# A change to a kernel

A Trainium2 kernel in raw Bass. Each change is traced through the code before it is run; then its result is given, and at the end why.

## The inputs

From the reference program:

~~~python
kernel_name = 'mk_hybrid_d2_jaxref_r8_736aa7'
~~~

The reference program's inputs, by name, type and shape:

~~~text
L0_attn_a_x: float32 [8, 256, 128]
L0_attn_a_W_q: float32 [64, 128]
L0_attn_a_W_k: float32 [64, 128]
L0_attn_a_W_v: float32 [1024, 128]
L0_attn_a_W_nudge: float32 [16, 4, 4]
L0_attn_a_chamber_bonus: float32 [16, 16]
L0_attn_a_W_out: float32 [128, 1024]
L0_attn_a_simple_roots: float32 [4, 4]
L0_attn_b_Wq: float32 [128, 1024]
L0_attn_b_Wk: float32 [128, 512]
L0_attn_b_Wv: float32 [128, 512]
L0_attn_b_Wo: float32 [1024, 128]
L0_ffn_W1: float32 [8, 128, 512]
L0_ffn_b1: float32 [8, 512]
L0_ffn_W2: float32 [8, 512, 128]
L0_ffn_b2: float32 [8, 128]
L0_ffn_Wr: float32 [128, 8]
L0_ffn_br: float32 [8]
L1_attn_a_b: float32 [256, 256]
L1_attn_a_Wqkv: float32 [128, 384]
L1_attn_a_bqkv: float32 [384]
L1_attn_a_Wout: float32 [128, 128]
L1_attn_a_bout: float32 [128]
L1_attn_b_ln_w: float32 [128]
L1_attn_b_ln_b: float32 [128]
L1_attn_b_Wq: float32 [128, 128]
L1_attn_b_Wk: float32 [128, 128]
L1_attn_b_Wv: float32 [128, 256]
L1_attn_b_conv_q: float32 [128, 4]
L1_attn_b_conv_k: float32 [128, 4]
L1_attn_b_conv_v: float32 [256, 4]
L1_attn_b_Wb: float32 [128, 4]
L1_attn_b_Wa: float32 [128, 4]
L1_attn_b_A_log: float32 [4]
L1_attn_b_dt_bias: float32 [4]
L1_attn_b_Wg: float32 [128, 256]
L1_attn_b_norm_w: float32 [64]
L1_attn_b_Wo: float32 [256, 128]
L1_ffn_w_gate: float32 [352, 128]
L1_ffn_w_up: float32 [352, 128]
L1_ffn_w_down: float32 [128, 352]
~~~

## The kernel

This version passes the check below. Parts that the changes do not touch are left out, as marked.

~~~python
from contextlib import ExitStack
import numpy as np
import concourse.bass as bass
from concourse import mybir
from concourse.alu_op_type import AluOpType as ALU
F32 = mybir.dt.float32
BF16 = mybir.dt.bfloat16
I32 = mybir.dt.int32
U32 = mybir.dt.uint32
ACT = mybir.ActivationFunctionType
AX = mybir.AxisListType.X
P = 128
D = 128
B, T = 8, 256
NT = B * T // P
TB = T // P
# ... lines 17 to 20 left out
        self.engine, self.semaphore, self.count = engine, semaphore, 0
# ... lines 22 to 24 left out
    def settle(self):
        self.engine.wait_ge(self.semaphore, self.count)
# ... lines 27 to 32 left out
    def sb(self, name, shape, dt=F32):
        return self.ctx.enter_context(self.nc.sbuf_tensor(f"{self.name}_{name}", shape, dt))
# ... lines 35 to 44 left out
def rsqrt_refined(link, nc, r, root, x, tmp, last=None):
    link(nc.vector.reciprocal(r, root))
    link(nc.vector.tensor_tensor(tmp, r, r, ALU.mult))
    link(nc.vector.scalar_tensor_tensor(tmp, tmp, -0.5, x, ALU.mult, ALU.mult))
    link(nc.vector.scalar_tensor_tensor(r, tmp, 1.5, r, ALU.add, ALU.mult))
# ... lines 50 to 91 left out
def norm_block(nc, g, name, src, dst, dstT, gain=None, shift=None):
    GROUP = 4
# ... lines 94 to 101 left out
        chain, var_ready, rstd_ready, normed, turned, stored = map(
            s.sem, ("chain", "var_ready", "rstd_ready", "normed", "turned", "stored"))
# ... lines 104 to 149 left out
E_, F_ = 8, 512
# ... lines 151 to 181 left out
        chain, logits_ready, centred, exps_ready, onehot_ready, counts_ready = map(
            s.sem, ("chain", "logits_ready", "centred", "exps_ready", "onehot_ready", "counts_ready"))
# ... lines 184 to 239 left out
def experts_block(nc, g, r):
    with ExitStack() as ctx:
        s = Scope(nc, ctx, "moe" + r.tag)
        xs = s.sb("xs", [P, NS, D])
        GROUP = 4
        HB = 3
# ... lines 246 to 253 left out
        ps_t = s.ps("ps_t", [P, 2, F_])
# ... lines 255 to 284 left out
            def turn_in(k):
                if k >= 1:
                    pe.wait_ge(xT_ready, k)
                for j in range(k * GROUP, min((k + 1) * GROUP, NS)):
                    ins = nc.tensor.transpose(ps_x[:, j % GROUP * P:(j % GROUP + 1) * P], xs[:, j, :], g.ident[:])
                ins.then_inc(x_turned, 1)
# ... lines 291 to 371 left out
        r.gate = s.sb("gate", [P, NT])
# ... lines 373 to 376 left out
H_, DH, DV = 16, 4, 64
GR = 4
HG = H_ // GR
def chamber_prepare_block(nc, g, a):
    HD = H_ * DH
    with ExitStack() as ctx:
        s = Scope(nc, ctx, "chp")
        square = s.sb("square", [P, NT, 2 * HD])
        norm2 = s.sb("norm2", [P, NT * 2 * H_])
        root = s.sb("root", [P, NT * 2 * H_])
        rnorm = s.sb("rnorm", [P, NT * 2 * H_])
        newton = s.sb("newton", [P, NT * 2 * H_])
        qkT = s.sb("qkT", [P, NT, P])
        sig = s.sb("sig", [P, NT * H_, DH])
        cbd = s.sb("cbd", [P, H_, 8])
# ... lines 392 to 444 left out
        def _(dve):
            link = Chain(dve, chain)
            dve.wait_ge(g.loaded["L0a"], 16 * g.n_loads["L0a"])
            cb = g.cb[:].rearrange("p (h c) -> p h c", h=H_)
# ... lines 449 to 460 left out
            dve.wait_ge(rn_ready, 2)
# ... lines 462 to 464 left out
            link(nc.vector.tensor_scalar(norm2[:, 0:NT * H_], rnorm[:, 0:NT * H_], float(DH) ** -0.5, None, ALU.mult))
            link(nc.vector.tensor_tensor(a.qk[:, :, 0:HD].rearrange("p n (h d) -> p n h d", d=DH),
                                         pqv[:, :, 0:HD].rearrange("p n (h d) -> p n h d", d=DH),
                                         norm2[:, 0:NT * H_].rearrange("p (n h) -> p n h", n=NT).unsqueeze(3).to_broadcast([P, NT, H_, DH]),
# ... lines 469 to 482 stand in the diff
                link(nc.vector.tensor_tensor(dif[:, :, 0:w], dif[:, :, 0:w], sig[:, :, rbit:rbit + 1].to_broadcast([P, NT * H_, w]), ALU.mult))
                if rbit:
                    link(nc.vector.tensor_tensor(lerp[:, :, 0:w], lerp[:, :, 0:w], dif[:, :, 0:w], ALU.add))
            by_tile = lambda m: m[:, :, 0].rearrange("p (b j h) -> p b j h", b=B, j=TB)
# ... lines 487 to 496 left out
def chamber_attention_block(nc, g, a):
# ... lines 498 to 500 left out
    with ExitStack() as ctx:
        s = Scope(nc, ctx, "cha")
        SR = 3
        wide = s.sb("wide", [P, 2, 2, TB, H_, 32], BF16)
        wideT = s.sb("wideT", [P, 2, 2, HG, T], BF16)
        rest = s.sb("rest", [P, TB, 2 * H_ * DH])
        V = s.sb("V", [P, 2, TB, H_, DV + 1])
        pr = s.sb("pr", [P, SR, T + P])
        rden = s.sb("rden", [P, 2, TB, 2])
        o = s.sb("o", [P, 2, TB, H_ * DV])
        oT = s.sb("oT", [P, 8, T])
        ps_s = s.ps("ps_s", [P, SR, 512])
        o_banks = s.ps("ps_o", [P, 2, 512])
        ps_o = [o_banks[:, k, 0:TB * 2 * (DV + 1)].rearrange("p (j h v) -> p j h v", j=TB, h=2) for k in range(2)]
        ps_t = s.ps("ps_t", [P, 2, 512])
        ps_v = s.ps("ps_v", [P, 512])
        PAIRS = H_ // 2
        (zeroed, widened, w_turned, w_stored, v_ready, v_stored, scored, expd, masked, summed, o_ready,
         o_turned, o_stored, proj, added, chain, kept, split_ready) = map(s.sem, (
             "zeroed", "widened", "w_turned", "w_stored", "v_ready", "v_stored", "scored", "expd", "masked", "summed",
             "o_ready", "o_turned", "o_stored", "proj", "added", "chain", "kept", "split_ready"))
        block = ctx.enter_context(nc.Block())
        HD = H_ * DH
# ... lines 524 to 529 stand in the diff
            nc.gpsimd.memset(V[:, :, :, :, DV:DV + 1], 1.0).then_inc(kept, 1)
            pool.wait_ge(zeroed, 1)
            nc.gpsimd.memset(wide[:, :, 0, :, :, BONUS], 1.0).then_inc(zeroed, 1)
            nc.gpsimd.memset(wide[:, :, 1, :, :, MAXIMUM], 1.0).then_inc(zeroed, 1)
            pool.wait_ge(zeroed, 3)
            def widen(b):
                if b >= 2:
                    pool.wait_ge(w_turned, NW * (b - 1))
                bonus = a.bonus3[:].rearrange("p k (j b h) -> p j h k b", j=TB, b=B)
                negmax = a.negmax3[:].rearrange("p k (b j h) -> p j h k b", j=TB, b=B)
                nc.gpsimd.tensor_copy(wide[:, b % 2, 0, :, :, MAXIMUM], negmax[:, :, :, :, b]).then_inc(widened, 1)
                nc.gpsimd.tensor_copy(wide[:, b % 2, 1, :, :, BONUS], bonus[:, :, :, :, b]).then_inc(widened, 1)
            widen(0)
            widen(1)
            for b in range(B):
                for h in range(H_):
                    i = b * H_ + h
                    pool.wait_ge(expd, i + 1)
# ... lines 548 to 584 stand in the diff
                    pe.wait_ge(w_stored, NW * (b + 1))
                if i >= SR:
                    pe.wait_ge(expd, i - SR + 1)
                t, r = h // GR, slice(h % GR * 32, h % GR * 32 + 32)
                kT, qT = wideT[r, b % 2, 1, t, :], wideT[r, b % 2, 0, t, :]
                nc.tensor.matmul(ps_s[:, i % SR, 0:T], lhsT=kT[:, 0:P], rhs=qT[:, 0:T], start=True, stop=True)
                nc.tensor.matmul(ps_s[:, i % SR, T:T + P], lhsT=kT[:, P:T], rhs=qT[:, P:T], start=True, stop=True).then_inc(scored, 1)
            def values(b, h):
                i = b * H_ + h
                if h == 0:
                    pe.wait_ge(v_stored, NV * (b + 1))
                    pe.wait_ge(kept, 1)
                pe.wait_ge(masked, i + 1)
                k = i // 2
                if k >= 2 and h % 2 == 0:
                    pe.wait_ge(o_ready, k - 1)
                p = pr[:, i % SR, :]
                out = ps_o[k % 2][:, :, h % 2, :]
# ... lines 603 to 674 stand in the diff
            def split_qk(b):
                if b >= 2:
                    dve.wait_ge(w_turned, NW * (b - 1))
                t = slice(b * TB, b * TB + TB)
                rows = lambda qk, groups: wide[:, b % 2, qk, :, :, 0:6 * DH].rearrange("p j h (g d) -> p j h g d", d=DH)[:, :, :, groups, :]
                source = lambda m, qk: m[:, :, qk * HD:(qk + 1) * HD].rearrange("p j (h d) -> p j h d", d=DH)
                src = a.qk[:, t, :]
                for q_groups, k_groups in ((Q_HIGH, K_HIGH), (Q_MID, K_MID), (Q_LOW, K_LOW)):
# ... lines 683 to 692 left out
                    if q_groups != Q_LOW:
                        for qk, groups in enumerate((q_groups, k_groups)):
                            link.issue(nc.vector.tensor_tensor(source(rest[:], qk), source(src, qk), rows(qk, groups)[:, :, :, 0, :], ALU.subtract))
                        link.settle()
                        src = rest[:]
# ... lines 698 to 719 stand in the diff
        norm_block(nc, g, "chln", g.x, g.xn, g.xnT)
        a = type("Chamber", (), {})()
        a.qk = g.xn
        a.bonus = s.sb("bonus", [P, TB, B, H_])
# ... lines 724 to 728 left out
def attention_block(nc, g, tag, heads, kv_heads, causal, w):
    with ExitStack() as ctx:
# ... lines 731 to 733 left out
        VW = kv_heads * D
# ... lines 735 to 737 left out
        scale = float(D) ** -0.5
        NBUF = 2 if heads > 1 else 4
# ... lines 740 to 743 left out
        V = s.sb("V", [P, NBUF, TB, VW])
        pr = s.sb("pr", [P, SOFT, 2 * T])
        prT = s.sb("prT", [P, 2, 2 * T])
        oT = s.sb("oT", [P, 2, heads, T])
# ... lines 748 to 752 left out
        ps_v = s.ps("ps_v", [P, 512])
        ps_s = s.ps("ps_s", [P, 2, 512])
        ps_p = s.ps("ps_p", [P, 512])
        ps_o = s.ps("ps_o", [P, 2, 512])
# ... lines 757 to 769 left out
        def _(pe):
            pe.wait_ge(g.loaded[w.group], 16 * g.n_loads[w.group])
            def prepare(b, c):
                if c < BK:
                    i = b * BK + c
                    if i >= 2:
                        pe.wait_ge(rotated, i - 1)
                    for u in range(2 * c, min(2 * c + 2, NQK)):
                        ins = nc.tensor.matmul(ps_q[:, i % 2, u % 2 * T:(u % 2 + 1) * T], lhsT=w.qk[:, u * D:(u + 1) * D],
                                               rhs=g.xnT[:, b * T:(b + 1) * T], start=True, stop=True)
                    ins.then_inc(qk_made, 1)
                else:
                    j = c - BK
                    n = b * TB + j
                    if n:
                        pe.wait_ge(v_ready, n)
                    if b >= NBUF and j == 0:
                        pe.wait_ge(added, TB * (b - NBUF + 1))
                    nc.tensor.matmul(ps_v[:, 0:VW], lhsT=g.xnT[:, n * P:(n + 1) * P], rhs=w.v, start=True, stop=True).then_inc(v_made, 1)
            def scores(i):
                b, h = divmod(i, heads)
                if h == 0:
                    pe.wait_ge(qk_ready, BK * (b + 1))
                if i >= 2:
                    pe.wait_ge(expd, i - 1)
                k = heads + h * kv_heads // heads
                for j in range(TB):
                    out = ps_s[:, i % 2, span(j)]
                    ins = nc.tensor.matmul(out, lhsT=qkT[:, b % NBUF, h, j * P:(j + 1) * P],
                                           rhs=qkT[:, b % NBUF, k, 0:out.shape[1]], start=True, stop=not causal)
                    if causal:
                        ins = nc.tensor.matmul(ps_s[:, i % 2, span(j).stop - P:span(j).stop], lhsT=g.ident_b[:], rhs=g.mask_b[:],
                                               start=False, stop=True)
                ins.then_inc(scored, 1)
# ... lines 804 to 811 left out
            def values(i):
                b, h = divmod(i, heads)
                if h == 0:
                    pe.wait_ge(v_ready, TB * (b + 1))
                pe.wait_ge(pT_ready, i + 1)
                if i >= 2:
                    pe.wait_ge(oT_ready, i - 1)
                kv = h * kv_heads // heads
                v = [V[:, b % NBUF, j, kv * D:(kv + 1) * D] for j in range(TB)]
                nc.tensor.matmul(ps_o[:, i % 2, 0:T], lhsT=v[0], rhs=prT[:, i % 2, 0:T], start=True, stop=False)
                late = P if causal else 0
                nc.tensor.matmul(ps_o[:, i % 2, late:T], lhsT=v[1], rhs=prT[:, i % 2, T:T + T - late],
                                 start=False, stop=True).then_inc(summed, 1)
            def project(b):
                pe.wait_ge(oT_ready, heads * (b + 1))
                pe.wait_ge(v_ready, TB * min(b + NBUF, B))
                for j in range(TB):
                    if b or j:
                        pe.wait_ge(added, TB * b + j)
                    for h in range(heads):
                        ins = nc.tensor.matmul(ps_v[:, 0:D], lhsT=oT[:, b % 2, h, j * P:(j + 1) * P], rhs=w.o[:, h * D:(h + 1) * D],
                                               start=(h == 0), stop=(h == heads - 1))
                    ins.then_inc(proj, 1)
# ... lines 835 to 968 left out
QB = 16
# ... lines 970 to 973 left out
    dve_link(nc.vector.tensor_reduce(amax, src, AX, ALU.max, apply_absolute_value=True))
# ... lines 975 to 984 left out
def ffn_weights_block(nc, g):
    W = 6 * P + IP
# ... lines 987 to 992 left out
        scale = s.sb("scale", [P, W // QB])
        inv = s.sb("inv", [P, W // QB])
        tp = s.ps("tp", [P, 3, 512])
        cleared, loaded, chain, quantised, turned = map(s.sem, ("cleared", "loaded", "chain", "quantised", "turned"))
# ... lines 997 to 1031 left out
def ffn_block(nc, g, tag):
    with ExitStack() as ctx:
        s = Scope(nc, ctx, "ff" + tag)
        NB = D // QB
        HB = IP // QB
        GROUP = 4
        NG = NT // GROUP
        GB = GROUP * NB
        LAG = 4
# ... lines 1041 to 1050 left out
        scale = s.sb("scale", [P, LAG, HB])
# ... lines 1052 to 1059 left out
        ps_g = s.ps("ps_g", [P, 2, 512])
        ps_u = s.ps("ps_u", [P, 2, 512])
        ps_t = s.ps("ps_t", [P, 512])
# ... lines 1063 to 1097 left out
        def _(pe):
            def turn_in(k):
                pe.wait_ge(xq_ready, k + 1)
                if k:
                    pe.wait_ge(x_stored, k)
                for m in range(GROUP):
                    ins = nc.tensor.transpose(ps_x[:, m * P:(m + 1) * P], xunit[:, k, m * P:(m + 1) * P], g.ident[:])
                ins.then_inc(x_turned, 1)
# ... lines 1106 to 1120 left out
            def project(n):
                pe.wait_ge(h_stored, n + 1)
                if n >= 2:
                    pe.wait_ge(added, n - 1)
                for c in range(IC):
                    ins = nc.tensor.matmul(ps_y[:, n % 2, 0:D], lhsT=hqT[:, n % 2, c, :], rhs=g.wdT[:, c, :], start=(c == 0), stop=(c == IC - 1))
                ins.then_inc(down, 1)
# ... lines 1128 to 1237 left out
DH_, HK_, HV_ = 4, 32, 64
KC = 4
VC = DH_ * HV_
def delta_project_block(nc, g, d):
    with ExitStack() as ctx:
        s = Scope(nc, ctx, "dlp")
        CH = 4
# ... lines 1245 to 1251 stand in the diff
        zeroed, chain, made, stored, convolved, turned, kept, gate_made, gate_kept = map(s.sem, (
            "zeroed", "chain", "made", "stored", "convolved", "turned", "kept", "gate_made", "gate_kept"))
        block = ctx.enter_context(nc.Block())
        @block.gpsimd
        def _(pool):
            nc.gpsimd.memset(padded[:], 0.0).then_inc(zeroed, 1)
# ... lines 1258 to 1320 stand in the diff
    with ExitStack() as ctx:
        s = Scope(nc, ctx, "dld")
        NH = NT * DH_
# ... lines 1324 to 1328 left out
        poly = s.sb("poly", [P, NT, DH_])
        rate = s.sb("rate", [P, DH_])
# ... lines 1331 to 1345 stand in the diff
        def _(act):
            act.wait_ge(g.loaded["L1b"], 16 * g.n_loads["L1b"])
            nc.scalar.activation(rate[:], d.A_log[:], ACT.Exp).then_inc(rate_ready, 1)
            act.wait_ge(abs_ready, 1)
            nc.scalar.activation(u[:], az[:], ACT.Exp, scale=-1.0).then_inc(exp_ready, 1)
            for m, src in enumerate((d.q, d.k)):
# ... lines 1352 to 1364 stand in the diff
            nc.tensor.transpose(ps_a[0:NH, 0:P], decay[:].rearrange("p n h -> p (n h)"), g.ident[:]).then_inc(turned, 1)
            pe.wait_ge(pT_ready, 1)
            nc.tensor.transpose(ps_p[:, 0:NH], pT[:], g.ident[0:NH, 0:NH]).then_inc(p_turned, 1)
        @block.sync
        def _(sp):
            sp.wait_ge(row_ready, 1)
            sp.dma_start(g.decay_rows.rearrange("(a b) -> a b", b=P), aT[:]).then_inc(row_out, 16)
            sp.wait_ge(row_out, 16)
        @block.vector
        def _(dve):
# ... lines 1375 to 1391 left out
            nc.vector.tensor_tensor(poly[:], poly[:], rate[:].unsqueeze(1).to_broadcast([P, NT, DH_]), ALU.mult).then_inc(exponent_ready, 1)
            for m in range(2):
                dve.wait_ge(squared, m + 1)
                nc.vector.tensor_reduce(norm2[:, m, :], by_head(square[:]), AX, ALU.add).then_inc(summed2, 1)
# ... lines 1396 to 1416 stand in the diff
    with ExitStack() as ctx:
        s = Scope(nc, ctx, "dlr")
        W = DH_ * P
# ... lines 1420 to 1429 left out
        X = s.sb("X", [P, 2, LEVELS - 1, DH_, P])
# ... lines 1431 to 1434 left out
        S = s.sb("S", [P, DH_, HV_])
        ps_t = s.ps("ps_t", [P, 512])
        ps_g = s.ps("ps_g", [P, 512])
        ps_x = s.ps("ps_x", [P, 2, 512])
# ... lines 1439 to 1448 stand in the diff
        block = ctx.enter_context(nc.Block())
        flat = lambda m: m.rearrange("p h t -> p (h t)")
# ... lines 1451 to 1465 left out
                rows = g.decay_rows[n * W:(n + 1) * W].rearrange("(o a) -> o a", o=1)
                sp.dma_start(spread[:, n % 4, :], rows.broadcast_to([P, W])).then_inc(spread_in[n % 4], 16)
# ... lines 1468 to 1476 stand in the diff
                for lvl in range(LEVELS):
                    if lvl == 0 and n >= 2:
                        pool.wait_ge(mt0_ready, n - 1)
                    if lvl and p:
                        pool.wait_ge(x_made, step_of(p - 1, lvl, c) + 1)
# ... lines 1482 to 1485 left out
        def _(pe):
# ... lines 1487 to 1568 left out
            for step in range(SEQS + 2):
                p, q, r = step, step - 1, step - 2
                prepare, invert, finish = p < SEQS, 0 <= q < SEQS, r >= 0
# ... lines 1572 to 1601 left out
        def _(act):
            def keep_turned(n):
                p, c = divmod(n, 2)
                act.wait_ge(turned, n + 1)
                if p >= 2:
                    act.wait_ge(kq_made, p - 1)
                nc.scalar.activation(T3[:, p % 2, c].rearrange("p a t -> p (a t)"), ps_t[:, 0:3 * P], ACT.Copy).then_inc(t3_ready, 1)
            def keep_first(n):
                p, c = divmod(n, 2)
                act.wait_ge(m0_turned, n + 1)
# ... lines 1612 to 1618 stand in the diff
            def keep_solved(r, c):
                act.wait_ge(u_made, 2 * r + c + 1)
                nc.scalar.activation(U[:, c, :], ps_u[:, 0, :], ACT.Copy).then_inc(u_ready, 1)
            for step in range(SEQS + 2):
                p, q, r = step, step - 1, step - 2
                prepare, invert, finish = p < SEQS, 0 <= q < SEQS, r >= 0
# ... lines 1625 to 1641 left out
        def _(dve):
# ... lines 1643 to 1696 left out
            def right_side(r):
                n = 2 * r + 1
                since = d.since[:, n, :].unsqueeze(2).to_broadcast([P, DH_, HV_])
# ... lines 1700 to 1707 left out
            for step in range(SEQS + 2):
                p, q, r = step, step - 1, step - 2
                prepare, invert, finish = p < SEQS, 0 <= q < SEQS, r >= 0
                for lvl in range(1, LEVELS):
# ... lines 1712 to 1720 left out
                    if prepare and lvl == 1:
                        scan(2 * p)
                        select(2 * p)
# ... lines 1724 to 1729 stand in the diff
                        decay(2 * p + 1)
                        first(2 * p)
                    if prepare and lvl == 5:
                        first(2 * p + 1)
def delta_output_block(nc, g, d):
    G4 = 4
    with ExitStack() as ctx:
# ... lines 1737 to 1740 left out
        oT = s.sb("oT", [P, 2, 2 * P])
        ps_t = s.ps("ps_t", [P, 2, 512])
        ps_y = s.ps("ps_y", [P, 2, 512])
        (chain, squared, reduced, mean_ready, inv_ready, gated, turned, stored, made, added) = map(s.sem, (
            "chain", "squared", "reduced", "mean_ready", "inv_ready", "gated", "turned", "stored", "made", "added"))
# ... lines 1746 to 1809 left out
        d.logits = s.sb("logits", [P, NT, 2 * DH_])
        d.beta = s.sb("beta", [P, NT, DH_])
        d.since = s.sb("since", [P, NT, DH_])
        d.gate = s.sb("gate", [P, NT, VC])
# ... lines 1814 to 1821 left out
        d.kb = s.sb("kb", [P, NT, P])
# ... lines 1823 to 1833 left out
def build(nc, dram, out):
    with ExitStack() as ctx:
# ... lines 1836 to 1839 left out
        g.xnT = s.sb("xnT", [P, NT * P])
        g.ident = s.sb("ident", [P, P])
        g.ones = s.sb("ones", [P, P])
        g.strict = s.sb("strict", [P, P])
        g.neg_half = s.sb("neg_half", [P, 512])
# ... lines 1845 to 1850 left out
        g.stored = nc.alloc_semaphore(name="stored")
        g.loads, g.loaded, g.n_loads = [], {}, {}
        g.sorted_x = nc.dram_tensor("sorted_x", (NS * P, D), F32, kind="Internal").ap()
        g.sorted_y = nc.dram_tensor("sorted_y", (NS * P, D), F32, kind="Internal").ap()
        for group in ("moe", "L0a", "L0b", "L1a", "L1b"):
            g.loaded[group], g.n_loads[group] = nc.alloc_semaphore(name="loaded_" + group), 0
# ... lines 1857 to 1860 left out
        g.ident_b = s.sb("ident_b", [P, P], BF16)
# ... lines 1862 to 1864 left out
        w1.qk, w1.v = w1_qkv, w1_qkv[:, 2 * D:3 * D]
# ... lines 1866 to 1878 left out
            load("L1b", tile[:], src)
            return tile
        d.w_qkv = part("w_qkv", 2 * P + VC, dram["d_w_qkv"])
        d.w_gba = part("w_gba", VC + 2 * DH_, dram["d_w_gba"])
# ... lines 1883 to 1887 left out
        d.taps = part("taps", 4 * KC, dram["d_taps"])
# ... lines 1889 to 1915 left out
        g.Wv = s.sb("Wv", [P, H_ * DV])
        g.Wao = s.sb("Wao", [P, 8, D])
        g.nudge_roots = s.sb("nudge_roots", [P, P])
        g.cb = s.sb("cb", [P, H_ * 16])
# ... lines 1920 to 1927 left out
        w0.qk = s.sb("w0_qk", [P, (QK + KV) * D])
# ... lines 1929 to 1986 left out
    taps = _np.concatenate([a["L1_attn_b_conv_q"], a["L1_attn_b_conv_k"], a["L1_attn_b_conv_v"]])
# ... lines 1988 to 1993 left out
        pair = _np.arange(P // 2)[None, :] // width
# ... lines 1995 to 2011 left out
~~~

## The check

Each version is built for the chip and then run in the instruction-level simulator with its race detector on. The run must end, and the outputs must be finite and agree with the reference within bounds. A version can fail by a data race, a semaphore race, a deadlock, NaN or inf, wrong values, a read of memory that it has not written, or a refusal by the build. The simulator fills memory that was never written with NaN and refuses most reads of bytes that still belong to an earlier tile. The race detector takes semaphore waits and drains, with what follows from them, as order. Queue order serves between TensorE's matmuls and transposes, except in the row-tile case below; on another engine it does not order a compute instruction's write after an earlier compute instruction's read, whatever the distance. It also counts as data races, when nothing orders them, two engines on one PSUM bank and 32-partition quadrant, reads included; two matmuls from different row tiles of one tiling mode into one bank and quadrant; and two Pool instructions in which different Q7 cores both read or both write the same 16 partitions, the cores being counted from each operand's start partition. A wait on an engine's compute instruction covers its earlier compute instructions. Most reads of SBUF or PSUM bytes last written under another tensor's name are refused, padding included.

## Change 1, to the kernel above

~~~diff
--- before.py
+++ after.py
@@ -469,14 +469,9 @@
                                          ALU.mult))
             sgv = sig[:].rearrange("p (n h) r -> p n h r", n=NT)
             lv = lerp[:].rearrange("p (n h) c -> p n h c", n=NT)
-            for n in range(NT):
-                nc.vector.tensor_tensor(lv[:, n], cbd[:], sgv[:, n, :, 3:4].to_broadcast([P, H_, 8]), ALU.mult).then_inc(chain, 1)
-                link.count += 1
-            link.settle()
-            for n in range(NT):
-                nc.vector.tensor_tensor(lv[:, n], lv[:, n], cb[:, :, 0:8], ALU.add).then_inc(chain, 1)
-                link.count += 1
-            link.settle()
+            every_tile = lambda m: m.unsqueeze(1).to_broadcast([P, NT, H_, 8])
+            link(nc.vector.tensor_tensor(lv, every_tile(cbd[:]), sgv[:, :, :, 3:4].to_broadcast([P, NT, H_, 8]), ALU.mult))
+            link(nc.vector.tensor_tensor(lv, lv, every_tile(cb[:, :, 0:8]), ALU.add))
             for rbit in (2, 1, 0):
                 w = 1 << rbit
                 link(nc.vector.tensor_tensor(dif[:, :, 0:w], lerp[:, :, w:2 * w], lerp[:, :, 0:w], ALU.subtract))
@@ -524,6 +519,7 @@
         NW = 4
         NV = TB * 2
         NO = TB * 2
+        TURN_IN, VALUES, TURN_OUT, PROJECT = range(1, 1 + NW), range(5, 5 + NV), range(9, 9 + NO), range(14, 14 + TB)
         @block.gpsimd
         def _(pool):
             nc.gpsimd.memset(wide[:], 0.0).then_inc(zeroed, 1)
@@ -548,37 +544,35 @@
                     diag = pr[:, i % SR, :].rearrange("p (a c) -> p a c", c=P)[:, 0:3:2, :]
                     nc.gpsimd.affine_select(out=diag, in_=diag, compare_op=ALU.is_ge, fill=0.0, base=0,
                                             pattern=[[0, 2], [1, P]], channel_multiplier=-1).then_inc(masked, 1)
-                if b + 2 < B:
-                    widen(b + 2)
+                    if h == H_ // 2 and b + 2 < B:
+                        widen(b + 2)
         @block.tensor
         def _(pe):
-            def prepare(b):
-                pe.wait_ge(widened, 2 * (b + 1))
-                pe.wait_ge(split_ready, b + 1)
-                for qk in range(2):
-                    for j in range(TB):
-                        i = NW * b + qk * TB + j
-                        if i % NW >= 2:
-                            pe.wait_ge(w_stored, i - 1)
-                        elif b >= 1:
-                            pe.wait_ge(w_stored, NW * b)
-                            if b >= 2:
-                                pe.wait_ge(o_stored, NO * (b - 1))
-                        for t in range(HG):
-                            ins = nc.tensor.matmul(ps_t[:, i % 2, t * P:(t + 1) * P],
-                                                   lhsT=wide[:, b % 2, qk, j, t * GR:(t + 1) * GR, :].rearrange("p h c -> p (h c)"),
-                                                   rhs=g.ident_b[:], start=True, stop=True)
-                        ins.then_inc(w_turned, 1)
-                for j in range(TB):
-                    for c in range(2):
-                        i = NV * b + 2 * j + c
-                        if i:
-                            pe.wait_ge(v_stored, i)
-                        if b >= 2 and c == 0 and j == 0:
-                            pe.wait_ge(added, TB * (b - 1))
-                        n = b * TB + j
-                        nc.tensor.matmul(ps_v[:], lhsT=g.xnT[:, n * P:(n + 1) * P], rhs=g.Wv[:, c * 512:(c + 1) * 512],
-                                         start=True, stop=True).then_inc(v_ready, 1)
+            def turn_in(b, u):
+                if u == 0:
+                    pe.wait_ge(widened, 2 * (b + 1))
+                    pe.wait_ge(split_ready, b + 1)
+                qk, j = divmod(u, TB)
+                i = NW * b + u
+                if i >= 2:
+                    pe.wait_ge(w_stored, i - 1)
+                if b >= 3 and u < 2:
+                    pe.wait_ge(o_stored, NO * (b - 3) + u + 3)
+                for t in range(HG):
+                    ins = nc.tensor.matmul(ps_t[:, i % 2, t * P:(t + 1) * P],
+                                           lhsT=wide[:, b % 2, qk, j, t * GR:(t + 1) * GR, :].rearrange("p h c -> p (h c)"),
+                                           rhs=g.ident_b[:], start=True, stop=True)
+                ins.then_inc(w_turned, 1)
+            def make_values(b, u):
+                j, c = divmod(u, 2)
+                i = NV * b + u
+                if i:
+                    pe.wait_ge(v_stored, i)
+                if b >= 3 and u == 0:
+                    pe.wait_ge(added, TB * (b - 2))
+                n = b * TB + j
+                nc.tensor.matmul(ps_v[:], lhsT=g.xnT[:, n * P:(n + 1) * P], rhs=g.Wv[:, c * 512:(c + 1) * 512],
+                                 start=True, stop=True).then_inc(v_ready, 1)
             def scores(b, h):
                 i = b * H_ + h
                 if h == 0:
@@ -603,72 +597,86 @@
                 nc.tensor.matmul(out[:, 0], lhsT=p[:, 0:P], rhs=V[:, b % 2, 0, h, :], start=True, stop=True)
                 nc.tensor.matmul(out[:, 1], lhsT=p[:, P:T], rhs=V[:, b % 2, 0, h, :], start=True, stop=False)
                 nc.tensor.matmul(out[:, 1], lhsT=p[:, T:T + P], rhs=V[:, b % 2, 1, h, :], start=False, stop=True).then_inc(summed, 1)
-            def project(b):
-                pe.wait_ge(o_ready, PAIRS * (b + 1))
-                for j in range(TB):
-                    for c in range(2):
-                        i = NO * b + 2 * j + c
-                        if i % 2 == 0:
-                            pe.wait_ge(w_stored, NW * min(b + 2, B))
-                        if i >= 2 and i % 4 >= 2:
-                            pe.wait_ge(o_stored, i - 1)
-                        for q in range(4):
-                            ins = nc.tensor.transpose(ps_t[:, i % 2, q * P:(q + 1) * P],
-                                                      o[:, b % 2, j, (4 * c + q) * P:(4 * c + q + 1) * P], g.ident[:])
-                        ins.then_inc(o_turned, 1)
-                for j in range(TB):
-                    pe.wait_ge(o_stored, NO * b + 2 * j + 2)
-                    pe.wait_ge(v_stored, NV * min(b + 2, B))
-                    if b or j:
-                        pe.wait_ge(added, TB * b + j)
-                    for c in range(8):
-                        ins = nc.tensor.matmul(ps_v[:, 0:D], lhsT=oT[:, c, j * P:(j + 1) * P], rhs=g.Wao[:, c, :],
-                                               start=(c == 0), stop=(c == 7))
-                    ins.then_inc(proj, 1)
-            prepare(0)
-            for b in range(B):
-                for h in range(H_ + 2):
-                    if h < H_:
-                        scores(b, h)
-                    if h >= 2:
-                        values(b, h - 2)
-                if b + 1 < B:
-                    prepare(b + 1)
-                project(b)
+            def turn_out(b, u):
+                j, c = divmod(u, 2)
+                i = NO * b + u
+                if u == 0:
+                    pe.wait_ge(o_ready, PAIRS * (b + 1))
+                if i >= 2:
+                    pe.wait_ge(o_stored, i - 1)
+                if b + 2 < B and u < 2:
+                    pe.wait_ge(w_stored, NW * (b + 2) + u + 3)
+                for q in range(4):
+                    ins = nc.tensor.transpose(ps_t[:, i % 2, q * P:(q + 1) * P],
+                                              o[:, b % 2, j, (4 * c + q) * P:(4 * c + q + 1) * P], g.ident[:])
+                ins.then_inc(o_turned, 1)
+            def project(b, j):
+                pe.wait_ge(o_stored, NO * b + 2 * j + 2)
+                pe.wait_ge(v_stored, NV * min(b + 3, B))
+                if b or j:
+                    pe.wait_ge(added, TB * b + j)
+                for c in range(8):
+                    ins = nc.tensor.matmul(ps_v[:, 0:D], lhsT=oT[:, c, j * P:(j + 1) * P], rhs=g.Wao[:, c, :],
+                                           start=(c == 0), stop=(c == 7))
+                ins.then_inc(proj, 1)
+            for u in range(NW):
+                turn_in(0, u)
+            for u in range(NV):
+                make_values(0, u)
+            for i in range((B + 1) * H_):
+                b, h = divmod(i, H_)
+                if b < B:
+                    scores(b, h)
+                if 2 <= i < B * H_ + 2:
+                    values((i - 2) // H_, (i - 2) % H_)
+                if b + 1 < B and h in TURN_IN:
+                    turn_in(b + 1, h - TURN_IN[0])
+                if b + 1 < B and h in VALUES:
+                    make_values(b + 1, h - VALUES[0])
+                if b and h in TURN_OUT:
+                    turn_out(b - 1, h - TURN_OUT[0])
+                if b and h in PROJECT:
+                    project(b - 1, h - PROJECT[0])
         @block.scalar
         def _(act):
-            def prepare(b):
-                for i in range(NW * b, NW * b + NW):
-                    act.wait_ge(w_turned, i + 1)
-                    qk, j = divmod(i % NW, TB)
-                    if b >= 2 and i % NW == 0:
-                        act.wait_ge(scored, H_ * (b - 1))
-                    nc.scalar.activation(wideT[:, b % 2, qk, :, j * P:(j + 1) * P], ps_t[:, i % 2, :].rearrange("p (t c) -> p t c", t=HG),
-                                         ACT.Copy).then_inc(w_stored, 1)
-                for i in range(NV * b, NV * b + NV):
-                    j, c = divmod(i % NV, 2)
-                    act.wait_ge(v_ready, i + 1)
-                    if b >= 2 and i % NV == 0:
-                        act.wait_ge(summed, H_ * (b - 1))
-                    nc.scalar.activation(V[:, b % 2, j, 8 * c:8 * c + 8, 0:DV], ps_v[:].rearrange("p (h v) -> p h v", v=DV),
-                                         ACT.Copy).then_inc(v_stored, 1)
-            prepare(0)
-            for b in range(B):
-                for h in range(H_):
-                    i = b * H_ + h
+            def keep_turned(b, u):
+                act.wait_ge(w_turned, NW * b + u + 1)
+                qk, j = divmod(u, TB)
+                if b >= 2 and u == 0:
+                    act.wait_ge(scored, H_ * (b - 1))
+                nc.scalar.activation(wideT[:, b % 2, qk, :, j * P:(j + 1) * P], ps_t[:, u % 2, :].rearrange("p (t c) -> p t c", t=HG),
+                                     ACT.Copy).then_inc(w_stored, 1)
+            def keep_values(b, u):
+                j, c = divmod(u, 2)
+                act.wait_ge(v_ready, NV * b + u + 1)
+                if b >= 2 and u == 0:
+                    act.wait_ge(summed, H_ * (b - 1))
+                nc.scalar.activation(V[:, b % 2, j, 8 * c:8 * c + 8, 0:DV], ps_v[:].rearrange("p (h v) -> p h v", v=DV),
+                                     ACT.Copy).then_inc(v_stored, 1)
+            def keep_out(b, u):
+                j, c = divmod(u, 2)
+                act.wait_ge(o_turned, NO * b + u + 1)
+                if b and u == 0:
+                    act.wait_ge(proj, TB * b)
+                nc.scalar.activation(oT[:, 4 * c:4 * c + 4, j * P:(j + 1) * P],
+                                     ps_t[:, u % 2, :].rearrange("p (q c) -> p q c", q=4), ACT.Copy).then_inc(o_stored, 1)
+            for u in range(NW):
+                keep_turned(0, u)
+            for u in range(NV):
+                keep_values(0, u)
+            for i in range((B + 1) * H_):
+                b, h = divmod(i, H_)
+                if b < B:
                     act.wait_ge(scored, i + 1)
                     if i >= SR:
                         act.wait_ge(summed, i - SR + 1)
                     nc.scalar.activation(pr[:, i % SR, :], ps_s[:, i % SR, 0:T + P], ACT.Exp).then_inc(expd, 1)
-                if b + 1 < B:
-                    prepare(b + 1)
-                for i in range(NO * b, NO * b + NO):
-                    j, c = divmod(i % NO, 2)
-                    act.wait_ge(o_turned, i + 1)
-                    if b and i % NO == 0:
-                        act.wait_ge(proj, TB * b)
-                    nc.scalar.activation(oT[:, 4 * c:4 * c + 4, j * P:(j + 1) * P],
-                                         ps_t[:, i % 2, :].rearrange("p (q c) -> p q c", q=4), ACT.Copy).then_inc(o_stored, 1)
+                if b + 1 < B and h in TURN_IN:
+                    keep_turned(b + 1, h - TURN_IN[0])
+                if b + 1 < B and h in VALUES:
+                    keep_values(b + 1, h - VALUES[0])
+                if b and h in TURN_OUT:
+                    keep_out(b - 1, h - TURN_OUT[0])
         @block.vector
         def _(dve):
             link = Chain(dve, chain)
@@ -698,22 +706,23 @@
             dve.wait_ge(zeroed, 3)
             split_qk(0)
             split_qk(1)
-            for b in range(B):
-                if b and b + 1 < B:
-                    split_qk(b + 1)
+            for b in range(B + 1):
                 for pair in range(PAIRS):
-                    k = b * PAIRS + pair
-                    dve.wait_ge(summed, 2 * (k + 1))
-                    if b >= 2 and pair == 0:
-                        dve.wait_ge(o_turned, NO * (b - 1))
-                    link(nc.vector.reciprocal(rden[:, k % 2], ps_o[k % 2][:, :, :, DV]))
-                    nc.vector.tensor_tensor(o[:, b % 2, :, pair * 2 * DV:(pair + 1) * 2 * DV].rearrange("p j (h v) -> p j h v", v=DV),
-                                            ps_o[k % 2][:, :, :, 0:DV], rden[:, k % 2].unsqueeze(3).to_broadcast([P, TB, 2, DV]),
-                                            ALU.mult).then_inc(o_ready, 1)
-                for j in range(TB):
-                    dve.wait_ge(proj, TB * b + j + 1)
-                    n = b * TB + j
-                    nc.vector.tensor_tensor(g.x[:, n, :], ps_v[:, 0:D], g.x[:, n, :], ALU.add).then_inc(added, 1)
+                    if b < B:
+                        k = b * PAIRS + pair
+                        dve.wait_ge(summed, 2 * (k + 1))
+                        if b >= 2 and pair == 0:
+                            dve.wait_ge(o_turned, NO * (b - 1))
+                        link(nc.vector.reciprocal(rden[:, k % 2], ps_o[k % 2][:, :, :, DV]))
+                        nc.vector.tensor_tensor(o[:, b % 2, :, pair * 2 * DV:(pair + 1) * 2 * DV].rearrange("p j (h v) -> p j h v", v=DV),
+                                                ps_o[k % 2][:, :, :, 0:DV], rden[:, k % 2].unsqueeze(3).to_broadcast([P, TB, 2, DV]),
+                                                ALU.mult).then_inc(o_ready, 1)
+                    if pair == PAIRS // 2 and b + 2 < B:
+                        split_qk(b + 2)
+                    if b and pair >= PAIRS - TB:
+                        n = (b - 1) * TB + pair - (PAIRS - TB)
+                        dve.wait_ge(proj, n + 1)
+                        nc.vector.tensor_tensor(g.x[:, n, :], ps_v[:, 0:D], g.x[:, n, :], ALU.add).then_inc(added, 1)
 def chamber_attention(nc, g):
     with ExitStack() as ctx:
         s = Scope(nc, ctx, "ch")
@@ -1245,7 +1254,8 @@
         GROUP = 4
         STEPS = CH * NT // GROUP
         padded = s.sb("padded", [P, 2, 2, T + KC - 1])
-        conv = s.sb("conv", [P, 2, 2, T])
+        CONV = 3
+        conv = s.sb("conv", [P, CONV, 2, T])
         ps_a = s.ps("ps_a", [P, 2, 512])
         ps_b = s.ps("ps_b", [P, 2, 512])
         ps_g = s.ps("ps_g", [P, 2, 512])
@@ -1258,63 +1268,64 @@
         @block.tensor
         def _(pe):
             pe.wait_ge(g.loaded["L1b"], 16 * g.n_loads["L1b"])
-            for m in range(STEPS + 1):
+            for m in range(STEPS + 2):
                 if m < STEPS:
                     c, k = divmod(m, NT // GROUP)
                     if m >= 2:
-                        pe.wait_ge(stored, m - 1)
+                        pe.wait_ge(stored, 2 * (m - 1))
                     nc.tensor.matmul(ps_a[:, m % 2, :], lhsT=d.w_qkv[:, c * P:(c + 1) * P],
                                      rhs=g.xnT[:, k * GROUP * P:(k + 1) * GROUP * P], start=True, stop=True).then_inc(made, 1)
-                if m >= 1:
-                    i = m - 1
+                if m < NT:
+                    if m >= 2:
+                        pe.wait_ge(gate_kept, 2 * (m - 1))
+                    nc.tensor.matmul(ps_g[:, m % 2, 0:VC + 2 * DH_], lhsT=g.xnT[:, m * P:(m + 1) * P], rhs=d.w_gba[:],
+                                     start=True, stop=True).then_inc(gate_made, 1)
+                if m >= 2:
+                    i = m - 2
                     pe.wait_ge(convolved, i + 1)
                     if i >= 2:
                         pe.wait_ge(kept, i - 1)
                     for t in range(GROUP):
                         ins = nc.tensor.transpose(ps_b[:, i % 2, t * P:(t + 1) * P],
-                                                  conv[:, i % 2, t // TB, t % TB * P:(t % TB + 1) * P], g.ident[:])
+                                                  conv[:, i % CONV, t // TB, t % TB * P:(t % TB + 1) * P], g.ident[:])
                     ins.then_inc(turned, 1)
-            for n in range(NT):
-                if n >= 2:
-                    pe.wait_ge(gate_kept, 2 * (n - 1))
-                nc.tensor.matmul(ps_g[:, n % 2, 0:VC + 2 * DH_], lhsT=g.xnT[:, n * P:(n + 1) * P], rhs=d.w_gba[:],
-                                 start=True, stop=True).then_inc(gate_made, 1)
         @block.scalar
         def _(act):
             act.wait_ge(zeroed, 1)
-            for m in range(STEPS + 1):
+            act.wait_ge(g.loaded["L1b"], 16 * g.n_loads["L1b"])
+            for m in range(STEPS + 2):
                 if m < STEPS:
+                    c = m // (NT // GROUP)
                     act.wait_ge(made, m + 1)
+                    if m >= CONV:
+                        act.wait_ge(turned, m - CONV + 1)
                     if m >= 2:
                         act.wait_ge(convolved, m - 1)
-                    nc.scalar.activation(padded[:, m % 2, :, KC - 1:], ps_a[:, m % 2, :].rearrange("p (b t) -> p b t", b=2),
-                                         ACT.Copy).then_inc(stored, 1)
-                if m >= 1:
-                    c, k = divmod(m - 1, NT // GROUP)
-                    act.wait_ge(turned, m)
+                    src = ps_a[:, m % 2, :].rearrange("p (b t) -> p b t", b=2)
+                    nc.scalar.activation(padded[:, m % 2, :, KC - 1:], src, ACT.Copy).then_inc(stored, 1)
+                    nc.scalar.activation(conv[:, m % CONV], src, ACT.Copy, scale=d.taps[:, c * KC + KC - 1:(c + 1) * KC]).then_inc(stored, 1)
+                if m < NT:
+                    act.wait_ge(gate_made, m + 1)
+                    nc.scalar.activation(d.gate[:, m, :], ps_g[:, m % 2, 0:VC], ACT.Silu).then_inc(gate_kept, 1)
+                    nc.scalar.activation(d.logits[:, m, :], ps_g[:, m % 2, VC:VC + 2 * DH_], ACT.Copy).then_inc(gate_kept, 1)
+                if m >= 2:
+                    c, k = divmod(m - 2, NT // GROUP)
+                    act.wait_ge(turned, m - 1)
                     dst = (d.q, d.k, d.v[:, :, 0:P], d.v[:, :, P:VC])[c]
                     nc.scalar.activation(dst[:, k * GROUP:(k + 1) * GROUP, :],
-                                         ps_b[:, (m - 1) % 2, :].rearrange("p (n c) -> p n c", n=GROUP), ACT.Silu).then_inc(kept, 1)
-            for n in range(NT):
-                act.wait_ge(gate_made, n + 1)
-                nc.scalar.activation(d.gate[:, n, :], ps_g[:, n % 2, 0:VC], ACT.Silu).then_inc(gate_kept, 1)
-                nc.scalar.activation(d.logits[:, n, :], ps_g[:, n % 2, VC:VC + 2 * DH_], ACT.Copy).then_inc(gate_kept, 1)
+                                         ps_b[:, m % 2, :].rearrange("p (n c) -> p n c", n=GROUP), ACT.Silu).then_inc(kept, 1)
         @block.vector
         def _(dve):
             link = Chain(dve, chain)
             dve.wait_ge(g.loaded["L1b"], 16 * g.n_loads["L1b"])
             for m in range(STEPS):
                 c = m // (NT // GROUP)
-                dve.wait_ge(stored, m + 1)
-                if m >= 2:
-                    dve.wait_ge(turned, m - 1)
-                out = conv[:, m % 2]
-                tap = lambda i: padded[:, m % 2, :, i:i + T]
-                w = lambda i: d.taps[:, c * KC + i:c * KC + i + 1]
-                link(nc.vector.tensor_scalar(out, tap(0), w(0), None, ALU.mult))
-                for i in range(1, KC):
-                    ins = nc.vector.scalar_tensor_tensor(out, tap(i), w(i), out, ALU.mult, ALU.add)
-                    if i < KC - 1:
+                dve.wait_ge(stored, 2 * (m + 1))
+                out = conv[:, m % CONV]
+                for i in range(KC - 1):
+                    ins = nc.vector.scalar_tensor_tensor(out, padded[:, m % 2, :, i:i + T], d.taps[:, c * KC + i:c * KC + i + 1], out,
+                                                         ALU.mult, ALU.add)
+                    if i < KC - 2:
                         link(ins)
                 ins.then_inc(convolved, 1)
 def delta_decay_block(nc, g, d):
@@ -1331,15 +1342,17 @@
         decay = s.sb("decay", [P, NT, DH_])
         square = s.sb("square", [P, NT, P])
         norm2 = s.sb("norm2", [P, 2, NT * DH_])
+        root = s.sb("root", [P, 2, NT * DH_])
+        newton = s.sb("newton", [P, 2, NT * DH_])
         rnorm = s.sb("rnorm", [P, 2, NT * DH_])
         aT = s.sb("aT", [NH, P])
         pT = s.sb("pT", [NH, P])
         ps_a = s.ps("ps_a", [P, 512])
         ps_p = s.ps("ps_p", [P, 512])
         (chain, abs_ready, exp_ready, rate_ready, exponent_ready, decay_ready, squared, summed2, norm_ready, rn_ready, turned, pT_ready, p_turned,
-         row_ready, row_out, beta_ready) = map(s.sem, (
+         row_ready, row_out, beta_ready, rnorm_ready, k_ready, scaled) = map(s.sem, (
              "chain", "abs_ready", "exp_ready", "rate_ready", "exponent_ready", "decay_ready", "squared", "summed2", "norm_ready", "rn_ready", "turned",
-             "pT_ready", "p_turned", "row_ready", "row_out", "beta_ready"))
+             "pT_ready", "p_turned", "row_ready", "row_out", "beta_ready", "rnorm_ready", "k_ready", "scaled"))
         block = ctx.enter_context(nc.Block())
         by_head = lambda m: m.rearrange("p n (h k) -> p (n h) k", k=HK_)
         @block.scalar
@@ -1352,13 +1365,20 @@
                 if m:
                     act.wait_ge(summed2, m)
                 nc.scalar.activation(square[:], src[:], ACT.Square).then_inc(squared, 1)
+            nc.scalar.activation(d.beta[:], d.logits[:, :, 0:DH_], ACT.Sigmoid).then_inc(beta_ready, 1)
+            act.wait_ge(norm_ready, 1)
+            nc.scalar.activation(root[:], norm2[:], ACT.Sqrt).then_inc(rn_ready, 1)
             act.wait_ge(exponent_ready, 1)
             nc.scalar.activation(decay[:], poly[:], ACT.Exp, scale=-1.0).then_inc(decay_ready, 1)
-            nc.scalar.activation(d.beta[:], d.logits[:, :, 0:DH_], ACT.Sigmoid).then_inc(beta_ready, 1)
         @block.gpsimd
         def _(pool):
-            pool.wait_ge(norm_ready, 1)
-            nc.gpsimd.tensor_tensor(rnorm[:], norm2[:], g.neg_half[:, 0:2 * NH].rearrange("p (a b) -> p a b", a=2), ALU.pow).then_inc(rn_ready, 1)
+            beta = d.beta[:].rearrange("p n h -> p (n h)").unsqueeze(2).to_broadcast([P, NH, HK_])
+            pool.wait_ge(rnorm_ready, 1)
+            nc.gpsimd.tensor_tensor(by_head(d.q[:]), by_head(d.q[:]), rnorm[:, 0, :].unsqueeze(2).to_broadcast([P, NH, HK_]), ALU.mult).then_inc(scaled, 1)
+            pool.wait_ge(k_ready, 1)
+            pool.wait_ge(beta_ready, 1)
+            nc.gpsimd.tensor_tensor(by_head(d.kb[:]), by_head(d.k[:]), beta, ALU.mult).then_inc(scaled, 1)
+            pool.wait_ge(scaled, 2)
         @block.tensor
         def _(pe):
             pe.wait_ge(decay_ready, 1)
@@ -1396,21 +1416,19 @@
             dve.wait_ge(summed2, 2)
             nc.vector.tensor_scalar(norm2[:], norm2[:], 1e-6, None, ALU.add).then_inc(norm_ready, 1)
             dve.wait_ge(rn_ready, 1)
-            link(nc.vector.tensor_scalar(rnorm[:, 0, :], rnorm[:, 0, :], float(HK_) ** -0.5, None, ALU.mult))
-            for m, x in enumerate((d.q, d.k)):
-                link(nc.vector.tensor_tensor(by_head(x[:]), by_head(x[:]), rnorm[:, m, :].unsqueeze(2).to_broadcast([P, NH, HK_]), ALU.mult))
-            dve.wait_ge(beta_ready, 1)
-            beta = d.beta[:].rearrange("p n h -> p (n h)").unsqueeze(2)
-            link(nc.vector.tensor_tensor(by_head(d.kb[:]), by_head(d.k[:]), beta.to_broadcast([P, NH, HK_]), ALU.mult))
-            vh = d.v[:].rearrange("p n (h v) -> p (n h) v", v=HV_)
-            link(nc.vector.tensor_tensor(vh, vh, beta.to_broadcast([P, NH, HV_]), ALU.mult))
+            rsqrt_refined(link, nc, rnorm[:], root[:], norm2[:], newton[:])
+            nc.vector.tensor_scalar(rnorm[:, 0, :], rnorm[:, 0, :], float(HK_) ** -0.5, None, ALU.mult).then_inc(rnorm_ready, 1)
+            nc.vector.tensor_tensor(by_head(d.k[:]), by_head(d.k[:]), rnorm[:, 1, :].unsqueeze(2).to_broadcast([P, NH, HK_]), ALU.mult).then_inc(k_ready, 1)
             dve.wait_ge(turned, 1)
             link(nc.vector.tensor_copy(aT[:], ps_a[0:NH, 0:P]))
             nc.vector.tensor_tensor_scan(pT[:], aT[:], g.ones[0:NH, :], 1.0, ALU.mult, ALU.mult).then_inc(pT_ready, 1)
             dve.wait_ge(pT_ready, 1)
             nc.vector.memset(aT[:, 0:1], 0.0).then_inc(row_ready, 1)
             dve.wait_ge(p_turned, 1)
-            link(nc.vector.tensor_copy(d.since[:].rearrange("p n h -> p (n h)"), ps_p[:, 0:NH]))
+            nc.vector.tensor_copy(d.since[:].rearrange("p n h -> p (n h)"), ps_p[:, 0:NH])
+            dve.wait_ge(beta_ready, 1)
+            vh = d.v[:].rearrange("p n (h v) -> p (n h) v", v=HV_)
+            link(nc.vector.tensor_tensor(vh, vh, d.beta[:].rearrange("p n h -> p (n h)").unsqueeze(2).to_broadcast([P, NH, HV_]), ALU.mult))
 def delta_rule_block(nc, g, d):
     LEVELS = 7
     SEQS = NT // 2
@@ -1439,10 +1457,10 @@
         ps_m = s.ps("ps_m", [P, 2, 2, DH_ * half])
         ps_u = s.ps("ps_u", [P, 2, VC])
         ps_o = s.ps("ps_o", [P, 2, VC])
-        (zeroed, chain, turned, t3_ready, sel_ready, products, lt_ready, masked, mt0_ready, m0_turned, m0_ready, x_made, x_ready,
+        (zeroed, x_zeroed, chain, turned, t3_ready, sel_ready, products, lt_ready, masked, mt0_ready, m0_turned, m0_ready, x_made, x_ready,
          gain_made, gain_added, kd_ready, u_made, u_ready, s_made, s_ready, kq_made, rhs_ready, o_made, o_ready,
          q_read, scanned) = map(s.sem, (
-             "zeroed", "chain", "turned", "t3_ready", "sel_ready", "products", "lt_ready", "masked", "mt0_ready", "m0_turned",
+             "zeroed", "x_zeroed", "chain", "turned", "t3_ready", "sel_ready", "products", "lt_ready", "masked", "mt0_ready", "m0_turned",
              "m0_ready", "x_made", "x_ready", "gain_made", "gain_added", "kd_ready", "u_made", "u_ready", "s_made", "s_ready",
              "kq_made", "rhs_ready", "o_made", "o_ready", "q_read", "scanned"))
         spread_in = [s.sem(f"spread_in{k}") for k in range(4)]
@@ -1468,9 +1486,8 @@
         @block.gpsimd
         def _(pool):
             nc.gpsimd.memset(LTm[:], 0.0).then_inc(zeroed, 1)
-            nc.gpsimd.memset(X[:], 0.0).then_inc(zeroed, 1)
             pool.wait_ge(g.loaded["L1b"], 16 * g.n_loads["L1b"])
-            pool.wait_ge(zeroed, 2)
+            pool.wait_ge(zeroed, 1)
             for n in range(NT):
                 p, c = divmod(n, 2)
                 pool.wait_ge(lt_ready, 2 * n + 1)
@@ -1612,7 +1629,7 @@
                 nc.scalar.activation(flat(M(p, c)), ps_t[:], ACT.Copy).then_inc(m0_ready, 1)
             def keep_below(q, lvl, c):
                 if q == 0 and lvl == 1:
-                    act.wait_ge(zeroed, 2)
+                    act.wait_ge(x_zeroed, 1)
                 act.wait_ge(x_made, step_of(q, lvl, c) + 1)
                 nc.scalar.activation(halves4(X[:, c, lvl - 1], lvl, 0),
                                      halves4(ps_x[:, c, :].rearrange("p (h t) -> p h t", h=DH_), lvl, 0), ACT.Copy).then_inc(x_ready, 1)
@@ -1724,6 +1741,8 @@
                     if prepare and lvl == 2:
                         scan(2 * p + 1)
                         select(2 * p + 1)
+                        if p == 0:
+                            nc.vector.memset(X[:], 0.0).then_inc(x_zeroed, 1)
                     if prepare and lvl == 3:
                         decay(2 * p)
                     if prepare and lvl == 4:
~~~

### Trace

1. Hunks, in order.
- Prepare block: 16+16 per-tile DVE ops on `lv` become two broadcast ops.
- Attention: index ranges `TURN_IN` 1..4, `VALUES` 5..8, `TURN_OUT` 9..12, `PROJECT` 14..15.
- Pool: `widen(b + 2)` moves to h == 8.
- PE and ACT: monolithic prepare/project are split into units spread over (B+1)*16 = 144 trips. They touch `ps_t` (2 banks), `ps_v` (1 bank), and `w_stored`, `o_stored`, `v_stored`, `added`.
- DVE: `split_qk(b + 2)` at pair 4, residual adds at pairs 6 and 7 one batch late.
- Delta project: `conv` gets 3 slots, ACT makes tap 3, `stored` counts 2 per step, gate matmuls are interleaved, and transposes lag 2.
- Decay: Pool pow becomes ACT Sqrt plus `rsqrt_refined`; Pool scales q and makes kb.
- Delta rule: X is zeroed by DVE under `x_zeroed`.

2. Prepare block. `lv` is [P,16,16,8], `every_tile(cbd[:])` has a zero step over n, and `sgv[:, :, :, 3:4]` broadcasts over c. That is three free dims, the form the neighbouring qk multiply uses. The values are those of the loops. Each `link` waits before the next op reads `lv`. Closed.

3. `ps_t` bank reuse, bank = u % 2. Block b issues turn_in(b+1, 0..3), then turn_out(b-1, 0..3).
- turn_in(3,0) runs in block 2. The last user of bank 0 is turn_out(0,2) from block 1, which makes `o_stored` 3. The wait is 4*(0)+0+3 = 3. u=1 waits for 4, matching turn_out(0,3).
- turn_in(2,·) runs in block 1 before any turn_out; `w_stored >= i - 1` covers turn_in(1, u+2).
- u = 2 waits for `w_stored` i-1, i.e. turn_in(b,0) stored.
- turn_out(0,0) in block 1 follows turn_in(2,2), item index 10, stored count 11; the wait is 4*2+0+3 = 11. u=1 waits for 12.
- turn_out(6,·) in block 7 has no turn_in before it; `o_stored >= i - 1` with i=24 is 23, covering turn_out(5,2), item 22. turn_out(7,·) is alike.
No bank is rewritten while ACT reads it.

4. `ps_v`. make_values(3,0) in block 2 follows project(0,1) of block 1; the wait `added >= TB*(3-2)` = 2 matches. make_values(2,0) in block 1 has no project before it. project(0,0) in block 1 follows make_values(2,3), item 11; `v_stored >= 4*3` = 12. project(6,0) waits for 32, all of them. project(b,1) waits for `added` 2b+1. ACT reads only between `v_ready` and the PE wait, and DVE only between `proj` and `added`, so these two never share the bank. Closed.

5. SBUF buffers in attention.
- `wideT[b%2]`: keep_turned(2,0) waits for `scored` 16, all of batch 0. scores wait for `w_stored` 4(b+1).
- `V[b%2]`: keep_values(2,0) waits for `summed` 16.
- `oT`: keep_out(1,0) waits for `proj` 2; project waits for `o_stored` 4b+2j+2, exactly the two halves of tile j.
- `o[b%2]`: DVE waits for `o_turned` 4(b-1).
- `wide[b%2]`: widen(2) and split_qk(2), in block 0, wait for `w_turned` 4, which is turn_in(0) complete. turn_in(2) in block 1 waits for `widened` 6 and `split_ready` 3.
- `rden[k%2]`: the chain wait after reciprocal k-1 covers the multiply k-2 on DVE.
The split's `rest` is reused only after chain waits. Closed.

6. Could the four queues lock? Does project(b-1,1) at h=15 need `added` from a DVE that is still waiting on PE? DVE pair 6 of block b waits for `summed` 16b+14, i.e. values(b,13), issued by PE in the same trip h=15 before project. It then waits for `proj` 2(b-1)+1, issued at h=14. So the add is reachable. DVE pair 7 needs values(b,15) at h=1 of block b+1, and that requires `o_ready` 8b+6 for pair 7's bank, already given. turn_out at h=9 needs `o_ready` 8b, all earlier.
ACT at trip i waits for `scored` i+1 and `summed` i-2; values(i-3) was issued at trip i-1. PE at h=6 waits for the `v_stored` of ACT's h=5, whose inputs PE has issued. Pool at h=8 waits for `w_turned` counts long past.
Last block b=8: values for i=128,129 finish; turn_out(7) waits for `o_ready` 64; DVE pairs 6,7 wait for `proj` 15, 16, and project(7,1) for `added` 15. It ends.

7. scores of adjacent heads use different 32-row groups, but `ps_s[:, i % SR]` repeats only at i+3 after `expd` i+1, and neighbouring scores use different banks. The interleaved units are full-height matmuls into other banks. Closed by `pe.wait_ge(expd, i - SR + 1)`.

8. Delta project: STEPS = 16 = NT. Trip m=2: PE waits for `stored` 2 (both ACT reads of ps_a[0]), gate waits for `gate_kept` 2, then the transpose of i=0 waits for `convolved` 1. ACT m=3 waits for `turned` 1 before overwriting conv[0], and `convolved` 2 before overwriting padded[1]. PE issued transpose 0 at m=2, so no cycle. ps_b[i%2] waits for `kept` i-1, and ACT reads ps_b[m%2] = (m-2)%2 after `turned` m-1. Trips 16 and 17 drain i=14 and 15.
Values: ACT writes tap 3 with `padded` offset 3, which equals the source; DVE adds taps 0..2 after `stored` 2(m+1), chain-linked. Every conv byte is written by ACT before DVE reads it. The taps pointer scale is [P,1]; ACT now waits for the L1b load. The Trainium skill's ScalarE page gives scale as an immediate or a [128,1] pointer, so the operand is legal; it names Copy handling only in passing and states no ban. PSUM is 6 banks.

9. Decay. ACT: squares, beta, Sqrt after `norm_ready`, then decay after `exponent_ready`, which DVE raised before the reductions. DVE waits for `rn_ready`, then `rsqrt_refined` writes `rnorm` and `newton` before reading them, from `root` written by ACT. The in-place scale touches rnorm[:,0], while the k multiply reads rnorm[:,1], disjoint. The last printed write of r in `rsqrt_refined` is linked.
Pool reads rnorm[:,0] after `rnorm_ready`, and d.k, d.beta after `k_ready`, `beta_ready`. ACT's reads of q and k are ordered through `squared` 2 and DVE. Pool operands all start at partition 0, so the cores match. All are in SBUF.
The `since` copy carries no increment; is it unordered at the end? The linked v multiply after it covers it. `beta_ready` has several waiters but one increment.

10. Delta rule. Pool raises `zeroed` once and waits for 1. X is memset by DVE in step 0 at lvl 2; ACT's first write is in step 1, after `x_zeroed` 1. PE readers come behind `x_ready`. DVE reaches the memset without needing an invert. No DVE write of X in step 1 is printed. A leftover wait for `zeroed` 2 in a left-out line would hang, but none is printed.

11. SBUF growth is 2 KiB for `conv` and 1 KiB for `root` plus `newton`; the totals cannot be formed from what is printed.

12. Weighing: no fault was found. The riskiest new accesses are the interleaved `ps_t` writes, closed by `pe.wait_ge(w_stored, NW * (b + 2) + u + 3)` and `pe.wait_ge(o_stored, NO * (b - 3) + u + 3)`, whose counts match by hand. The residue is unseen lines around `zeroed`. The forecast is a pass.

Verdict before the run: it passes the check (chance of passing: 87 in 100).

### Result

The version passed the check.

## Why change 1 passed

A near version failed with a semaphore race:

~~~text
SemaphoreRace: DVE (I-16957) increments semaphore 109:dlr_zeroed from 1 to 2 and is not ordered after Pool (I-14410)'s wait for it >= 1, which can be met by Pool (I-14407) (incremented it to 1) and also by this update: on hardware the wait may pass after either.
~~~

From that version to this one:

~~~diff
--- before.py
+++ after.py
@@ -1458,8 +1458,8 @@
         ps_u = s.ps("ps_u", [P, 2, VC])
         ps_o = s.ps("ps_o", [P, 2, VC])
-        (zeroed, chain, turned, t3_ready, sel_ready, products, lt_ready, masked, mt0_ready, m0_turned, m0_ready, x_made, x_ready,
+        (zeroed, x_zeroed, chain, turned, t3_ready, sel_ready, products, lt_ready, masked, mt0_ready, m0_turned, m0_ready, x_made, x_ready,
          gain_made, gain_added, kd_ready, u_made, u_ready, s_made, s_ready, kq_made, rhs_ready, o_made, o_ready,
          q_read, scanned) = map(s.sem, (
-             "zeroed", "chain", "turned", "t3_ready", "sel_ready", "products", "lt_ready", "masked", "mt0_ready", "m0_turned",
+             "zeroed", "x_zeroed", "chain", "turned", "t3_ready", "sel_ready", "products", "lt_ready", "masked", "mt0_ready", "m0_turned",
              "m0_ready", "x_made", "x_ready", "gain_made", "gain_added", "kd_ready", "u_made", "u_ready", "s_made", "s_ready",
              "kq_made", "rhs_ready", "o_made", "o_ready", "q_read", "scanned"))
@@ -1630,5 +1630,5 @@
             def keep_below(q, lvl, c):
                 if q == 0 and lvl == 1:
-                    act.wait_ge(zeroed, 2)
+                    act.wait_ge(x_zeroed, 1)
                 act.wait_ge(x_made, step_of(q, lvl, c) + 1)
                 nc.scalar.activation(halves4(X[:, c, lvl - 1], lvl, 0),
@@ -1743,5 +1743,5 @@
                         select(2 * p + 1)
                         if p == 0:
-                            nc.vector.memset(X[:], 0.0).then_inc(zeroed, 1)
+                            nc.vector.memset(X[:], 0.0).then_inc(x_zeroed, 1)
                     if prepare and lvl == 3:
                         decay(2 * p)
~~~

The place most open to breaking is the move of X's zeroing from Pool to DVE.

Pool raises `zeroed` with the `LTm` memset and waits `pool.wait_ge(zeroed, 1)`. DVE clears X in step 0 at lvl 2 with `nc.vector.memset(X[:], 0.0).then_inc(x_zeroed, 1)`. ACT's first copy into X, in step 1, waits `act.wait_ge(x_zeroed, 1)`. Each semaphore has one increment of 1 and a wait that only it can meet.

The near version let DVE's memset raise `zeroed`. The message says so: DVE (I-16957) takes `dlr_zeroed` from 1 to 2, unordered after Pool (I-14410)'s wait for >= 1, which Pool (I-14407) or DVE could meet. If DVE came first, Pool could pass before its own `LTm` memset had finished. Before the change both increments were Pool's and its wait was for 2, the full count, so either order was sound.

The deciding rule comes from the message: an increment able to meet a wait must be ordered after it, or after the increments that the wait counted, unless that wait needs it. Of the four lines that differ, the increment moves the race off `zeroed`, the ACT wait follows it, and the two lines of the declaration supply the semaphore.

The rotation of the two `ps_t` banks in attention also holds, by the `w_stored` and `o_stored` waits in `turn_in` and `turn_out`.

On a chip. No chip run of this version is shown, and a pass in the simulator leaves that open.

The trace in hindsight. The forecast was right. The interleaved `ps_t` and `ps_v` counts recount correctly: 3 and 4 for `turn_in(3, ·)`, 11 and 12 for `turn_out(0, ·)`, 23 for i = 24, and `added` 2 and `v_stored` 12. Step 10 decided the X move: one `zeroed` increment, one `x_zeroed`. It never asked why two semaphores are needed, so the near version's race went unnamed, and step 12 ranked `ps_t` as riskiest instead. Step 10 on DVE writes and PE reads of X rested on left-out lines. The pass settles in the build and the simulator the doubts about a leftover wait for `zeroed` 2, the Copy with a pointer scale, and the space totals left open in step 11.

To carry over. When a memset moves to another engine, check every wait on the semaphore it used to raise: if an unordered increment from the new engine can meet a smaller wait there, give the moved memset its own semaphore and change its reader's wait to match.
